# A change to a kernel

A Trainium2 kernel in raw Bass. Each change is traced through the code before it is run; then its result is given, and at the end why.

## The inputs

The reference program's inputs, by name, type and shape:

~~~text
L0_attn_a_x: float32 [4, 2048, 256]
L0_attn_a_Wq: float32 [256, 256]
L0_attn_a_bq: float32 [256]
L0_attn_a_Wk: float32 [256, 256]
L0_attn_a_bk: float32 [256]
L0_attn_a_Wv: float32 [256, 256]
L0_attn_a_bv: float32 [256]
L0_attn_a_Wo: float32 [256, 256]
L0_attn_a_bo: float32 [256]
L0_attn_b_W_KQV: float32 [768, 256]
L0_attn_b_W_O: float32 [256, 256]
L0_ffn_scores: float32 [1024, 8]
L0_ffn_expert_weights: float32 [1024, 2]
L0_ffn_expert_indices: int32 [1024, 2]
L0_ffn_w1: float32 [8, 256, 1024]
L0_ffn_w2: float32 [8, 1024, 256]
L0_ffn_bias: float32 [256]
~~~

## The kernel

This version passes the check below. Parts that the changes do not touch are left out, as marked.

~~~python
from contextlib import ExitStack
import numpy as np
import concourse.bass as bass
from concourse import mybir
F32 = mybir.dt.float32
BF16 = mybir.dt.bfloat16
I32 = mybir.dt.int32
ALU = mybir.AluOpType
ACT = mybir.ActivationFunctionType
AX_X = mybir.AxisListType.X
P = 128
B, L, D = 4, 2048, 256
H, DH = 16, 16
KD = D // P
TT = L // P
QW = 512
NQ = L // QW
E, FF, TOPK = 8, 1024, 2
FT = 1024
NFT = FT // P
NF = FF // P
EPS = 1e-5
MASKED = -1e30
LOWEST = -3.0e38
SLOTS = 4
GROUP = 4
NPART = 6
Q_PARTS = (0, 0, 0, 1, 1, 2)
K_PARTS = (0, 1, 2, 0, 1, 0)
POS = 12
UNITS = sum(4 * (qt + 1) for qt in range(NQ))
BLOCKS = sum(4 * (qt + 1) for qt in range(NQ))
LOADS = 2 * NPART
CONSTS = 16 * 13
BLOCK = [(qt, kb, max(0, P * (kb - 4 * qt))) for qt in reversed(range(NQ)) for kb in range(4 * qt + 4)]
UNIT = [(qb, kc, QW if kc < qt else P * (qb - 4 * qt + 1))
        for qt in reversed(range(NQ)) for qb in range(4 * qt, 4 * qt + 4) for kc in range(qt + 1)]
HI_UNITS = sum(1 for qb, _, _ in UNIT if qb >= TT // 2)
LO, HI = -1, -2
LO_STEP, HI_STEP = 5, 32
FIRST_LO = next(n for n, x in enumerate(BLOCK) if x[0] == 1)
def stream(with_next):
    return [([n] if with_next else []) + ([LO] if n == LO_STEP else []) +
            ([HI] if with_next and n == HI_STEP else []) for n in range(BLOCKS)]
FIRST_STREAM = list(range(UNITS)) + [HI]
ITEMS = UNITS + 2
MBANKS = 3
assert ITEMS % MBANKS == 0
LAST_GROUP = {3: 3, 6: 2, 8: 1, 9: 0}
FIRST_GROUP = {0: 3, 4: 2, 7: 1, 9: 0}
GROUPS = BLOCKS // 4
ROT = 8
PV_LAG = 6
SUM_STEP, TURN_STEP = 5, 7
ACC_STEP = {19: 3, 31: 2, 39: 1}
def steps_of(h):
    return [(0, n) for n in range(ROT, BLOCKS)] + [(1, n) for n in range(ROT)]
def projections():
    seq = [("q", u) for u in range(2 * NQ)] + [("v", t) for t in range(TT // 2)]
    rest = [x for i in range(TT // 2) for x in (("v", TT // 2 + i), ("q", 2 * NQ + i))]
    done = 0
    for i, x in enumerate(rest):
        seq.append(x)
        while done < len(FIRST_STREAM) * (i + 1) // len(rest):
            seq.append(("m", done))
            done += 1
    return seq
PROJECTIONS = projections()
JOBS = [x for x in PROJECTIONS if x[0] != "m"]
def build(nc, x_in, w_a, wo_a, bqk_a, bv_a, bo_a, w_b, wo_b, cos_t, sin_t, q_pos, k_pos, ones_rows,
          ident_in, mask_in, sel_in, e_w, e_idx, w1, w2, fbias, out):
    x_a = nc.dram_tensor("x_after_a", (B * L, D), F32, kind="Internal").ap()
    x_raw = nc.dram_tensor("x_before_ffn", (B * FT, D), F32, kind="Internal").ap()
    with ExitStack() as ctx:
        def sb(name, shape, dt=F32):
            return ctx.enter_context(nc.sbuf_tensor(name, shape, dt))
        def sem(name):
            return ctx.enter_context(nc.semaphore(name))
        xb = sb("xb", [P, TT, D])
        xn = sb("xn", [P, TT, D])
        xT_f = sb("xT", [P, KD * L])
        parts_f = sb("parts", [P, 12 * L // 2])
# ... lines 83 to 119 left out
        oh = xT_f[:, :].rearrange("p (t d) -> p t d", d=D)
        parts = parts_f[:, :].bitcast(BF16).rearrange("p (a n) -> p a n", n=L)
        stacks = stack_f[:, :].bitcast(BF16).rearrange("p (a n) -> p a n", n=L)
        qf, res, rot1, rot2 = (probs[:, 2 * i:2 * i + 2, :] for i in range(4))
        epick = probs[:, 0, 0:E * NFT * TOPK].rearrange("p (e t k) -> p e t k", e=E, t=NFT)
        o_t = acc_sb[:, :, 0:D]
        staged = parts_f[:, 6 * L // 2:6 * L // 2 + TT * D].rearrange("p (t d) -> p t d", d=D)
        w1_sb = stack_f[:, 0:2 * KD * FF].rearrange("p (s k f) -> p s k f", s=2, k=KD)
        w2_sb = stack_f[:, 2 * KD * FF:].rearrange("p (s f d) -> p s f d", s=2, f=NF)
        hid = parts_f[:, 0:2 * NF * QW].rearrange("p (s f n) -> p s f n", s=2, f=NF)
        facc = v_all[:, 0:NFT, :]
        def part(proj, half, i):
            return parts[:, (half * 2 + proj) * 3 + i, :]
        def q_stack(s):
            return stacks[:, 2 * s, :]
        def k_stack(s):
            return stacks[:, 2 * s + 1, :]
        ps_s = ctx.enter_context(nc.psum_tensor("ps_s", [P, 3, QW], F32))
        ps_m = ctx.enter_context(nc.psum_tensor("ps_m", [P, MBANKS, QW], F32))
        ps_acc = ctx.enter_context(nc.psum_tensor("ps_acc", [P, QW], F32))
        ps_o = ctx.enter_context(nc.psum_tensor("ps_o", [P, QW], F32))
        c_ps = [ps_m[:, i, 0:P // 2].bitcast(BF16) for i in range(MBANKS)]
        def ring(i):
            return (ps_s[:, 0, :], ps_s[:, 1, :], ps_s[:, 2, :], ps_acc[:, :])[i % 4]
        def s_bank(j, n):
            return (n + j) % 3, (1, 4, 4)[n] if j == 0 and n < 3 else 3
        passed = sem("passed")
        consts_in = sem("consts_in")
        weights_in = sem("weights_in")
        xb_in = sem("xb_in")
        xn_in = sem("xn_in")
        x_stored = sem("x_stored")
        ones_in = sem("ones_in")
        q_scaled = sem("q_scaled")
# ... lines 154 to 161 left out
        xn_turned = sem("xn_turned")
# ... lines 163 to 171 left out
        qk_split = sem("qk_split")
# ... lines 173 to 180 left out
        acc_out = sem("acc_out")
        sum_mm = sem("sum_mm")
# ... lines 183 to 185 left out
        o_norm = sem("o_norm")
        stack_free = sem("stack_free")
# ... lines 188 to 195 left out
        ew_in = [sem("ew_in0"), sem("ew_in1")]
        h_mm = sem("h_mm")
        gelu_out = sem("gelu_out")
        fy_mm = sem("fy_mm")
        fy_added = sem("fy_added")
# ... lines 201 to 203 left out
        def upto(per, ly, b16, n, more=0):
            return b16 * per + (per * (ly * B * H + n) + more)
        def item_count(ly, hb, h, at):
            if h is None:
                return upto(ITEMS, ly, hb, 0, at)
            return upto(ITEMS, ly, hb, h, len(FIRST_STREAM) + at)
        def turned(ly, b16, n):
            return b16 + (ly * (B * TT + NFT) + n)
        def item_at(more, n):
            return sum(len(x) for x in stream(more)[:n])
        def freed(ly, b16, kind, i):
            return ((res_out, rotated)[ly] if kind == "q" else v_ready,
                    b16 + (i + 1 if ly and kind == "q" else ly * B * TT + i + 1))
        block = ctx.enter_context(nc.Block())
        @block.sync
        def _(sp):
# ... lines 220 to 225 left out
            def weights(ly):
                w, w_o = ((w_a, wo_a), (w_b, wo_b))[ly]
                n = w.shape[1]
                sp.dma_start(wqkv[:, :, 0:n], w.rearrange("(k p) n -> p k n", p=P)).then_inc(weights_in, 16)
                sp.dma_start(wo[:, :, :], w_o.rearrange("(k p) n -> p k n", p=P)).then_inc(weights_in, 16)
                for s in range(SLOTS):
                    sp.dma_start(k_stack(s)[c_row[ly]:c_row[ly] + 3, :], ones_rows).then_inc(ones_in, 16)
            def load_stack(ly, b16, h):
                s = h % SLOTS
                half, r = h // 8, 16 * (h % 8)
                sp.wait_ge(stack_free, upto(1, ly, b16, h, 1))
                sp.sem_inc(passed, 1)
                if h % 8 == 0:
                    sp.wait_ge(qk_split, upto(1, ly, b16, 8 * half + 8))
                for stack, source, proj in ((q_stack(s), Q_PARTS, 0), (k_stack(s), K_PARTS, 1)):
                    for g, i in enumerate(source):
                        to = prod_row[ly] + 16 * g
                        sp.dma_start(stack[to:to + 16, :], part(proj, half, i)[r:r + 16, :]).then_inc(stack_in[s], 16)
                if ly == 0:
                    sp.dma_start(q_stack(s)[0:POS, :], q_pos[h]).then_inc(stack_in[s], 16)
                    sp.dma_start(k_stack(s)[0:POS, :], k_pos[h]).then_inc(stack_in[s], 16)
            def load_rows(ly, b16, h, g):
                s = h % SLOTS
                first = (TT // 2 * P, 0)[g]
                if g:
                    before = item_count(ly, b16, h, LO_STEP + 1 if h + 1 < H else 0)
                elif h == 0:
                    before = item_count(ly, b16, None, UNITS)
                else:
                    before = item_count(ly, b16, h - 1, HI_STEP + 2)
                sp.wait_ge(item_used, before + 1)
                for i in range(3):
                    row = q_stack(s)[c_row[ly] + i:c_row[ly] + i + 1, first:first + TT // 2 * P]
                    sp.dma_start(row, crow[TT // 2 * i:TT // 2 * (i + 1), g, :]).then_inc(rows_in[g][s], 16)
            def rows_of(x, b, n=TT):
                return x.rearrange("(b t p) d -> p b t d", p=P, t=n)[:, bass.ds(b, 1), :, :]\
                    .rearrange("p o t d -> p (o t) d")
            stored = 32 * B + 16
            def batch(ly, b, last):
                b16 = b * TT
                x_from = (x_in, x_a)[ly]
                for h in range(3):
                    load_stack(ly, b16, h)
                load_rows(ly, b16, 0, 0)
                load_rows(ly, b16, 0, 1)
                sp.wait_ge(x_stored, b * 32 + (ly * stored + 1))
                sp.sem_inc(passed, 1)
                sp.dma_start(xb[:, :, :], rows_of(x_from, b)).then_inc(xb_in, 16)
                sp.wait_ge(xn_turned, turned(ly, b16, TT))
                sp.sem_inc(passed, 1)
                if last:
                    sp.dma_start(xn[:, 0:NFT, :], rows_of(x_raw, 0, NFT)).then_inc(xn_in, 16)
                else:
                    sp.dma_start(xn[:, :, :], rows_of(x_from, b + 1)).then_inc(xn_in, 16)
                for h in range(H):
                    if h + 3 < H:
                        load_stack(ly, b16, h + 3)
                    if h + 1 < H:
                        load_rows(ly, b16, h + 1, 0)
                        load_rows(ly, b16, h + 1, 1)
                sp.wait_ge((x_ready, y_added)[ly], upto(1, ly, b16, TT))
                sp.sem_inc(passed, 1)
                sp.dma_start(rows_of(x_raw, b, NFT), xb[:, 0:NFT, :]).then_inc(x_stored, 16)
                sp.wait_ge(x_staged, upto(1, ly, b16, TT))
                sp.sem_inc(passed, 1)
                sp.dma_start(rows_of((x_a, out)[ly], b), staged).then_inc(x_stored, 16)
            for ly in range(2):
                weights(ly)
                sp.dma_start(xn[:, :, :], rows_of((x_in, x_a)[ly], 0)).then_inc(xn_in, 16)
                with sp.Fori(0, B - 1) as b:
                    batch(ly, b, False)
                batch(ly, B - 1, True)
                sp.wait_ge(x_stored, ly * stored + 32 * B + 1)
                sp.dma_start(xb[:, 0:NFT, :], rows_of(x_raw, 0, NFT)).then_inc(xb_in, 16)
                with sp.Fori(0, E // 2) as ep:
                    for s in range(2):
                        sp.wait_ge(fy_mm, ly * E * NFT + ep * 2 * NFT + s * NFT + 1)
                        sp.sem_inc(passed, 1)
                        sp.dma_start(w1_sb[:, s, :, :], w1[bass.ds(2 * ep + s, 1), :, :]
                                     .rearrange("o (k p) f -> p (o k) f", p=P)).then_inc(ew_in[s], 16)
                        sp.dma_start(w2_sb[:, s, :, :], w2[bass.ds(2 * ep + s, 1), :, :]
                                     .rearrange("o (f p) d -> p (o f) d", p=P)).then_inc(ew_in[s], 16)
                sp.wait_ge(ffn_out, (ly + 1) * NFT)
                to = (x_a, out)[ly][0:FT, :].rearrange("(t p) d -> p t d", p=P)
                sp.dma_start(to, xb[:, 0:NFT, :]).then_inc(x_stored, 16)
                sp.wait_ge(x_stored, (ly + 1) * stored + 1)
        @block.gpsimd
        def _(pool):
            pool.memset(v_head[:, :, :, :], 1.0).then_inc(pool_step, 1)
            pool.memset(zeros[:, :], 0.0).then_inc(pool_step, 1)
# ... lines 316 to 318 left out
            def copy_v_head(slot, h):
                pool.sem_inc(passed, 1)
                pool.tensor_copy(v_head[:, slot, :, 0:DH], v_all[:, :, bass.ds(DH * h, DH)])\
                    .then_inc(v_head_ready, 1)
            def split_max(ly, hb, h, g):
                cols = (slice(TT // 2, TT), slice(0, TT // 2))[g]
                pool.wait_ge(m_ready, upto(2, ly, hb, h, g + 1))
                pool.sem_inc(passed, 1)
                pool.tensor_copy(cpart[:, g, 0, :], negmax[:, cols]).then_inc(pool_step, 1)
                pool.wait_ge(pool_step, upto(2 * per_group, ly, hb, h, steps + g * per_group + 1))
                pool.tensor_tensor(cres[:, g, :], negmax[:, cols], cpart[:, g, 0, :], ALU.subtract)\
                    .then_inc(pool_step, 1)
                pool.wait_ge(pool_step, upto(2 * per_group, ly, hb, h, steps + g * per_group + 2))
                pool.sem_inc(passed, 1)
                pool.tensor_copy(cpart[:, g, 1, :], cres[:, g, :]).then_inc(pool_step, 1)
                pool.wait_ge(pool_step, upto(2 * per_group, ly, hb, h, steps + g * per_group + 3))
                pool.tensor_tensor(cpart[:, g, 2, :], cres[:, g, :], cpart[:, g, 1, :], ALU.subtract)\
                    .then_inc(c_ready, 1)
            def head(ly, hb, h, slot, col_head):
                split_max(ly, hb, h, 0)
                split_max(ly, hb, h, 1)
                copy_v_head(slot, col_head)
            for ly in range(2):
                with pool.Fori(0, B) as b:
                    b16 = b * TT
                    for u in range(4 * NQ):
# ... lines 345 to 349 left out
                                .then_inc(roped, 1)
                        else:
                            half, proj, n = u // 8, u // 4 % 2, u % 4
                            p2, p3 = (part(proj, half, i)[:, n * QW:(n + 1) * QW] for i in (1, 2))
                            pool.wait_ge(part2_out, upto(1, ly, b16, u + 1))
                            pool.tensor_tensor(p3, res[:, u % 2, :], p2, ALU.subtract).then_inc(qk_split, 1)
                    split_max(ly, b16, 0, 0)
                    pool.wait_ge(v_ready, upto(1, ly, b16, TT))
                    copy_v_head(0, 0)
                    split_max(ly, b16, 0, 1)
                    with pool.Fori(0, (H - 2) // 2) as i:
                        hb = b16 + 2 * i
                        for j in range(2):
                            head(ly, hb, j + 1, (j + 1) % 2, 2 * i + j + 1)
                    head(ly, b16, H - 1, (H - 1) % 2, H - 1)
                    for t in range(TT):
                        pool.wait_ge((x_ready, y_added)[ly], upto(1, ly, b16, t + 1))
                        pool.tensor_tensor(staged[:, t, :], xb[:, t, :], fb_bc[:, :], ALU.add).then_inc(x_staged, 1)
                pool.wait_ge(xb_in, 16 * (ly + 1) * (B + 1))
                done = steps + (ly + 1) * 2 * B * H * per_group
                for t in range(NFT):
                    pool.wait_ge(fy_added, (ly + 1) * E * NFT)
                    pool.tensor_tensor(xb[:, t, :], xb[:, t, :], facc[:, t, :], ALU.add).then_inc(pool_step, 1)
                for t in range(NFT):
                    pool.wait_ge(pool_step, done + t + 1)
                    pool.tensor_tensor(xb[:, t, :], xb[:, t, :], fb_bc[:, :], ALU.add).then_inc(ffn_out, 1)
                steps += NFT
        @block.scalar
        def _(act):
            def turn_out(ly, b16, n):
                for t in range(n):
                    act.wait_ge(xn_turned, turned(ly, b16, t + 1))
                    act.activation(xT[:, :, t * P:(t + 1) * P],
                                   ps_m[:, t % MBANKS, 0:D].rearrange("p (k n) -> p k n", k=KD), ACT.Copy)\
                        .then_inc(xT_ready, 1)
            def std(norm):
                act.wait_ge(var_ready, norm + 1)
                act.activation(sd[:, :], vpe[:, :], ACT.Sqrt).then_inc(sd_ready, 1)
            def acc_evac(ly, hb, h, qt):
                act.wait_ge(pv_mm, upto(GROUPS, ly, hb, h, {3: 4, 2: 7, 1: 9, 0: 10}[qt]))
                if qt == NQ - 1:
                    act.wait_ge(sum_mm, upto(1, ly, hb, h, 1))
                act.activation(acc_sb[:, qt, :], ps_acc[:, :], ACT.Copy).then_inc(acc_out, 1)
            def exp_block(ly, hb, h, j, n, opening):
                qt, kb, q0 = BLOCK[n]
                act.wait_ge(s_mm, upto(BLOCKS, ly, hb, h, n + 1))
                if not opening:
                    act.wait_ge(pv_mm, upto(GROUPS, ly, hb, h, n // 4 - 1))
                act.activation(probs[:, n % 8, 0:QW - q0], ps_s[:, s_bank(j, n)[0], q0:QW], ACT.Exp)\
                    .then_inc(exp_done, 1)
            def head(ly, hb, h, j, more, after):
                for dh, n in steps_of(h):
# ... lines 402 to 409 left out
                    if dh and n == SUM_STEP + 1:
                        act.wait_ge(sum_mm, upto(1, ly, hb, h, 2))
                        act.activation(osum[:, :], ps_o[:, :], ACT.Copy).then_inc(sum_out, 1)
            def place(u, i):
                half, proj, n = u // 8, u // 4 % 2, u % 4
                return part(proj, half, i)[:, n * QW:(n + 1) * QW]
            def part1(ly, b16, u):
                half, proj = u // 8, u // 4 % 2
                if u == 2 * NQ:
                    act.wait_ge(x_stored, b16 * 2 + (ly * (32 * B + 16) + 1))
                if ly == 0:
                    act.wait_ge(qk_mm, upto(1, ly, b16, u + 1))
                    act.activation(place(u, 0), ring(JOBS.index(("q", u))), ACT.Identity,
                                   bias=bqk[:, proj, half:half + 1]).then_inc(part1_out, 1)
                else:
                    act.wait_ge(roped, b16 + (u + 1))
                    act.activation(place(u, 0), qf[:, u % 2, :], ACT.Copy).then_inc(part1_out, 1)
            def part2(ly, b16, u):
                act.wait_ge(res_out, upto(1, ly, b16, u + 1))
                act.activation(place(u, 1), res[:, u % 2, :], ACT.Copy).then_inc(part2_out, 1)
            act.wait_ge(consts_in, CONSTS)
            act.activation(bqk[:, 0, :], bqk[:, 0, :], ACT.Copy, scale=DH ** -0.5).then_inc(q_scaled, 1)
            for ly in range(2):
                act.wait_ge(weights_in, 32 * (ly + 1))
                for at in ((0,), (0, 3 * D))[ly]:
                    act.activation(wqkv[:, :, at:at + D], wqkv[:, :, at:at + D], ACT.Copy, scale=DH ** -0.5)\
                        .then_inc(q_scaled, 1)
                if ly == 0:
                    act.wait_ge(q_scaled, 1)
                std(ly * (B + 1))
                with act.Fori(0, B) as b:
                    b16 = b * TT
                    turn_out(ly, b16, TT)
                    for kind, i in PROJECTIONS:
                        if kind == "v" and ly:
                            act.wait_ge(v_mm, upto(1, ly, b16, i + 1))
# ... lines 446 to 451 left out
                                part2(ly, b16, i - ly - 1)
                            if i % (2 * NQ) == 2 * NQ - 1:
                                for k in range(i - ly + 1, i + 1):
                                    part2(ly, b16, k - 1)
                                    part1(ly, b16, k)
                                part2(ly, b16, i)
                    for n in range(ROT):
                        exp_block(ly, b16, 0, 0, n, True)
                    with act.Fori(0, H // GROUP - 1) as i:
                        hb = b16 + GROUP * i
                        for j in range(GROUP):
                            head(ly, hb, j, j, True, None)
                    for j in range(GROUP):
                        h = H - GROUP + j
                        head(ly, b16, h, j, h + 1 < H, b + (ly * (B + 1) + 1))
                    for t in range(TT):
                        act.wait_ge(ot_mm, upto(1, ly, b16, t + 1))
                        if t >= 4:
                            act.wait_ge(y_mm, upto(1, ly, b16, t - 3))
                        act.activation(o_t[:, t % 4, :], ps_m[:, t % MBANKS, 0:D], ACT.Copy).then_inc(ot_out, 1)
                turn_out(ly, B * TT, NFT)
                with act.Fori(0, E // 2) as ep:
                    for s in range(2):
                        for n in range(2):
                            step = ep * 4 + (ly * E * 2 + 2 * s + n)
                            act.wait_ge(fy_mm, step * 4 + NFT + 1 - 4)
                            for f in range(NF):
                                act.wait_ge(h_mm, step * NF + f + 1)
                                act.activation(hid[:, n, f, :], ring(f), ACT.Gelu).then_inc(gelu_out, 1)
        @block.tensor
        def _(pe):
            pe.wait_ge(consts_in, CONSTS)
            pe.wait_ge(pool_step, 2)
            pe.sem_inc(stack_free, SLOTS)
            for done in (acc_out, sum_mm, o_norm, x_stored):
                pe.sem_inc(done, 1)
            def turn_xn(ly, b16, n):
                for t in range(n):
                    pe.wait_ge(xn_ready, b16 + (ly * (B + 1) * TT + t + 1))
                    if t >= MBANKS:
                        pe.wait_ge(xT_ready, turned(ly, b16, t - MBANKS + 1))
                    for k in range(KD):
                        mm = pe.transpose(ps_m[:, t % MBANKS, k * P:(k + 1) * P], xn[:, t, k * P:(k + 1) * P],
                                          identf[:, :])
                    mm.then_inc(xn_turned, 1)
            def project(ly, b16, job):
                kind, i = JOBS[job]
# ... lines 499 to 501 left out
                if kind == "v":
                    to = ring(job * (1, 2)[ly])
                    for k in range(KD):
                        mm = pe.matmul(to[:, 0:D], xT[:, k, i * P:(i + 1) * P], wqkv[:, k, 2 * D:3 * D],
                                       start=(k == 0), stop=(k == KD - 1))
                    mm.then_inc(v_mm, 1)
                    return
                half, proj, n = i // 8, i // 4 % 2, i % 4
# ... lines 510 to 512 left out
                for bank, at in outs:
                    at += half * P
                    for k in range(KD):
                        mm = pe.matmul(ring(bank), wqkv[:, k, at:at + P], xT[:, k, n * QW:(n + 1) * QW],
                                       start=(k == 0), stop=(k == KD - 1))
                mm.then_inc(qk_mm, 1)
            def item(ly, hb, h, at, what, slot):
                before = item_count(ly, hb, h, at)
# ... lines 521 to 525 left out
                if h is not None or at >= MBANKS:
                    pe.wait_ge(item_used, before - MBANKS + 1)
                if what in (LO, HI):
                    pe.transpose(c_ps[bank][0:3 * TT // 2, :], cpart[:, g, :, :].rearrange("p i t -> p (i t)"),
# ... lines 530 to 537 left out
            def stack_count(ly, hb, h, slot):
                per_a, per_b = 16 * (LOADS + 2), 16 * LOADS
                per = (per_a, per_b)[ly]
                before = per_a * B * (H // SLOTS) if ly else 0
                return hb * (per // SLOTS) + (before + per // SLOTS * (h - slot) + per)
            def rows_count(ly, hb, h, slot):
                per = 16 * 3
                return hb * (per // SLOTS) + per // SLOTS * (ly * B * H + h - slot + SLOTS)
            def scores(ly, hb, h, n, slot, opening):
# ... lines 547 to 557 left out
                if kb >= 4 * qt:
                    mm = pe.matmul(ps_s[:, bank, q0:q0 + P], identb[:, :], early[:, :], start=False, stop=True,
                                   skip_group_check=True)
                mm.then_inc(s_mm, 1)
            def times_v(ly, hb, h, g, slot):
                fresh = g in FIRST_GROUP
                if fresh:
                    pe.wait_ge(acc_out, upto(NQ, ly, hb, h, NQ - FIRST_GROUP[g]))
                if g == GROUPS - 1:
                    pe.matmul(ps_acc[:, :], zeros[0:P // 2, :], q_stack(slot)[0:P // 2, 0:QW], start=True, stop=False,
                              skip_group_check=True).then_inc(stack_free, 1)
                    fresh = False
                pe.wait_ge(exp_done, upto(BLOCKS, ly, hb, h, 4 * g + 4))
# ... lines 571 to 576 left out
                for r, tile, lo, hi in pieces:
                    n = 4 * g + r
                    _, kb, q0 = BLOCK[n]
                    mm = pe.matmul(ps_acc[32 * tile:32 * tile + 32, lo:hi], v_head[:, slot % 2, kb, :],
                                   probs[:, n % 8, lo - q0:hi - q0], start=fresh, stop=g in LAST_GROUP,
                                   skip_group_check=True)
                mm.then_inc(pv_mm, 1)
            def sum_up(ly, hb, h):
                pe.wait_ge(acc_out, upto(NQ, ly, hb, h, NQ + 1))
                pe.wait_ge(o_norm, upto(1, ly, hb, h, 1))
                for qt in range(NQ):
                    mm = pe.matmul(ps_o[32 * qt:32 * qt + 32, :], sel[:, :], acc_sb[:, qt, :], start=True, stop=True)
                mm.then_inc(sum_mm, 1)
            def turn_sum(ly, hb, h):
                pe.wait_ge(sum_out, upto(1, ly, hb, h, 1))
                for c in range(4):
                    mm = pe.transpose(ps_o[:, c * P:(c + 1) * P], osum[:, c * P:(c + 1) * P], identf[:, :])
                mm.then_inc(o_mm, 1)
            def one_block(ly, hb, h, n, slot, more, opening):
                scores(ly, hb, h, n, slot, opening)
                at = item_at(more, n)
                for what in stream(more)[n]:
                    item(ly, hb, h, at, what, (slot + 1) % SLOTS)
                    at += 1
                if n >= PV_LAG and (n - PV_LAG) % 4 == 0:
                    times_v(ly, hb, h, (n - PV_LAG) // 4, slot)
# ... lines 603 to 615 left out
            for ly in range(2):
                pe.wait_ge(weights_in, 32 * (ly + 1))
                pe.wait_ge(q_scaled, (2, 4)[ly])
                pe.wait_ge(ones_in, 16 * SLOTS * (ly + 1))
                with pe.Fori(0, B) as b:
                    b16 = b * TT
# ... lines 622 to 637 left out
                    for j in range(GROUP):
                        h = H - GROUP + j
                        head(ly, b16, h, j, h + 1 < H, h + 2 < H)
                    pe.wait_ge(o_norm, upto(1, ly, b16, H, 1))
                    for t in range(TT + 2):
                        if t < TT:
                            if t >= MBANKS:
                                pe.wait_ge(ot_out, upto(1, ly, b16, t - MBANKS + 1))
                            for k in range(KD):
                                mm = pe.transpose(ps_m[:, t % MBANKS, k * P:(k + 1) * P], oh[:, t, k * P:(k + 1) * P],
                                                  identf[:, :])
                            mm.then_inc(ot_mm, 1)
                        if t >= 2:
                            pe.wait_ge(ot_out, upto(1, ly, b16, t - 1))
                            if t - 2 >= 4:
                                pe.wait_ge(y_added, upto(1, ly, b16, t - 5))
                            for k in range(KD):
                                mm = pe.matmul(ring(t - 2)[:, 0:D], o_t[:, (t - 2) % 4, k * P:(k + 1) * P],
                                               wo[:, k, :], start=(k == 0), stop=(k == KD - 1))
                            mm.then_inc(y_mm, 1)
                    pe.wait_ge(y_added, upto(1, ly, b16, TT))
                turn_xn(ly, B * TT, NFT)
                pe.wait_ge(xT_ready, turned(ly, B * TT, NFT))
                if ly == 0:
                    pe.sem_inc(fy_mm, NFT + 1)
                with pe.Fori(0, E // 2) as ep:
                    for s in range(2):
                        pe.wait_ge(ew_in[s], 32 * (ly * (E // 2) + ep + 1))
                        for n in range(2):
                            step = ep * 4 + (ly * E * 2 + 2 * s + n)
                            for f in range(NF):
                                if f >= 4:
                                    pe.wait_ge(gelu_out, step * NF + f - 3)
                                for k in range(KD):
                                    mm = pe.matmul(ring(f), w1_sb[:, s, k, f * P:(f + 1) * P],
                                                   xT[:, k, n * QW:(n + 1) * QW], start=(k == 0), stop=(k == KD - 1))
                                mm.then_inc(h_mm, 1)
                            pe.wait_ge(gelu_out, step * NF + NF)
                            for t in range(4):
                                if t >= 2:
                                    pe.wait_ge(fy_added, step * 4 + t - 1)
                                for f in range(NF):
                                    mm = pe.matmul(ps_m[:, t % 2, 0:D], hid[:, n, f, t * P:(t + 1) * P],
                                                   w2_sb[:, s, f, :], start=(f == 0), stop=(f == NF - 1))
                                mm.then_inc(fy_mm, 1)
                            pe.wait_ge(fy_added, step * 4 + 4)
        @block.vector
        def _(dve):
            dve.memset(part_max[:, :, :], LOWEST).then_inc(dve_step, 1)
            dve.wait_ge(consts_in, CONSTS)
            dve.tensor_copy(eixf[:, :, :], eix[:, :, :]).then_inc(dve_step, 1)
            dve.wait_ge(dve_step, 2)
# ... lines 690 to 696 left out
            ln_steps = 6
            def norm(nth):
                def base(k):
                    return nth * ln_steps + (setup_steps + k)
                dve.wait_ge(xn_in, nth * 16 + 16)
                for t in range(TT):
                    mm = dve.bn_stats(stats[:, t, :], xn[:, t, :])
                mm.then_inc(dve_step, 1)
                dve.wait_ge(dve_step, base(1))
                dve.sem_inc(passed, 1)
                for t in range(TT):
                    mm = dve.bn_aggr(mv[:, t, :], stats[:, t, :])
                mm.then_inc(dve_step, 1)
                dve.wait_ge(dve_step, base(2))
                dve.tensor_scalar_add(vpe[:, :], mv[:, :, 1], EPS).then_inc(var_ready, 1)
                dve.wait_ge(sd_ready, nth + 1)
                dve.reciprocal(r0[:, :], sd[:, :]).then_inc(dve_step, 1)
                dve.wait_ge(dve_step, base(3))
                dve.tensor_tensor(r1[:, :], r0[:, :], r0[:, :], ALU.mult).then_inc(dve_step, 1)
                dve.wait_ge(dve_step, base(4))
                dve.tensor_tensor(r1[:, :], r1[:, :], vpe[:, :], ALU.mult).then_inc(dve_step, 1)
                dve.wait_ge(dve_step, base(5))
                dve.tensor_scalar(r1[:, :], r1[:, :], -0.5, 1.5, ALU.mult, ALU.add).then_inc(dve_step, 1)
                dve.wait_ge(dve_step, base(6))
                dve.tensor_tensor(rstd[:, :], r0[:, :], r1[:, :], ALU.mult).then_inc(rstd_out, 1)
                dve.wait_ge(rstd_out, nth + 1)
                for t in range(TT):
                    dve.tensor_scalar(xn[:, t, :], xn[:, t, :], mv[:, t, 0:1], rstd[:, t:t + 1],
                                      ALU.subtract, ALU.mult).then_inc(xn_ready, 1)
            def use_item(ly, hb, h, at, what):
                before = item_count(ly, hb, h, at)
                bank = (len(FIRST_STREAM) * (h is not None) + at) % MBANKS
                dve.wait_ge(item_mm, before + 1)
                if what in (LO, HI):
                    g = (1, 0)[what == HI]
# ... lines 732 to 738 left out
                else:
                    dve.reduce_max(part_max[:, qb, kc:kc + 1], ps_m[:, bank, 0:w], AX_X).then_inc(item_used, 1)
                if what + 1 in (HI_UNITS, UNITS):
                    g = (HI_UNITS, UNITS).index(what + 1)
                    cols = (slice(TT // 2, TT), slice(0, TT // 2))[g]
                    dve.wait_ge(item_used, before + 1)
                    dve.tensor_reduce(negmax[:, cols], part_max[:, cols, :], AX_X, ALU.max, negate=True)\
                        .then_inc(m_ready, 1)
            def beside(ly, hb, h, more, n):
                at = item_at(more, n)
                for what in stream(more)[n]:
                    use_item(ly, hb, h, at, what)
                    at += 1
            def normalise(ly, hb, h, col):
                o = ps_o[:, :].rearrange("p (c q d) -> p q c d", c=4, q=NQ)
                dve.wait_ge(o_mm, upto(1, ly, hb, h, 1))
                dve.reciprocal(recip[:, :, :], o[:, :, :, DH]).then_inc(recip_out, 1)
                dve.wait_ge(recip_out, upto(1, ly, hb, h, 1))
                dve.tensor_tensor(oh[:, :, bass.ds(col, DH)].rearrange("p (q c) d -> p q c d", c=4), o[:, :, :, 0:DH],
                                  recip[:, :, :].rearrange("p q (c o) -> p q c o", o=1).broadcast_to([P, NQ, 4, DH]),
                                  ALU.mult).then_inc(o_norm, 1)
            def head(ly, hb, h, more, more2, col, nth):
                if not more:
                    for n in range(ROT, BLOCKS):
                        beside(ly, hb, h, more, n)
                    norm(nth)
                for dh, n in steps_of(h):
                    if dh and more:
                        beside(ly, hb, h + 1, more2, n)
                    if not dh and more:
                        beside(ly, hb, h, more, n)
                normalise(ly, hb, h, col)
            def rotate(b16, u):
                n = u % 4
                cols = slice(n * QW, (n + 1) * QW)
                job = JOBS.index(("q", u))
                dve.wait_ge(qk_mm, upto(1, 1, b16, u + 1))
                if u >= 2:
                    dve.wait_ge(roped, b16 + (u - 1))
                dve.tensor_tensor(rot1[:, u % 2, :], ring(2 * job), cosb[:, cols], ALU.mult)
                dve.tensor_tensor(rot2[:, u % 2, :], ring(2 * job + 1), sinb[:, cols], ALU.mult).then_inc(rotated, 1)
            def place(u, i):
                half, proj, n = u // 8, u // 4 % 2, u % 4
                return part(proj, half, i)[:, n * QW:(n + 1) * QW]
            def rest(ly, b16, u):
                half, proj = u // 8, u // 4 % 2
                dve.wait_ge(part1_out, upto(1, ly, b16, u + 1))
                if u >= 2:
                    dve.wait_ge(qk_split, upto(1, ly, b16, u - 1))
                if ly == 0:
                    dve.scalar_tensor_tensor(out=res[:, u % 2, :], in0=ring(JOBS.index(("q", u))),
                                             scalar=bqk[:, proj, half:half + 1], in1=place(u, 0),
                                             op0=ALU.add, op1=ALU.subtract).then_inc(res_out, 1)
                else:
                    dve.tensor_tensor(res[:, u % 2, :], qf[:, u % 2, :], place(u, 0), ALU.subtract)\
                        .then_inc(res_out, 1)
            def part3(b16, u):
                dve.wait_ge(part2_out, upto(1, 1, b16, u + 1))
                dve.tensor_tensor(place(u, 2), res[:, u % 2, :], place(u, 1), ALU.subtract).then_inc(qk_split, 1)
            for ly in range(2):
                norm(ly * (B + 1))
                with dve.Fori(0, B) as b:
                    b16 = b * TT
                    for kind, i in PROJECTIONS:
                        if kind == "m":
                            use_item(ly, b16, None, i, FIRST_STREAM[i])
                        elif kind == "v" and ly == 0:
                            dve.wait_ge(v_mm, upto(1, ly, b16, i + 1))
# ... lines 807 to 826 left out
                    for h in range(H - GROUP, H):
                        head(ly, b16, h, h + 1 < H, h + 2 < H, DH * h, b + (ly * (B + 1) + 1))
                    dve.wait_ge(xb_in, 16 * (b + 1) + 16 * ly * (B + 1))
                    for t in range(TT + 1):
                        if t < TT:
                            dve.wait_ge(y_mm, upto(1, ly, b16, t + 1))
                            dve.tensor_tensor(xb[:, t, :], xb[:, t, :], ring(t)[:, 0:D], ALU.add)\
                                .then_inc(y_added, 1)
                        if ly == 0 and t >= 1:
                            dve.wait_ge(y_added, upto(1, ly, b16, t))
                            dve.tensor_tensor(xb[:, t - 1, :], xb[:, t - 1, :], bo_bc, ALU.add)\
                                .then_inc(x_ready, 1)
                dve.memset(facc, 0.0).then_inc(facc_zero, 1)
                dve.wait_ge(facc_zero, ly + 1)
                with dve.Fori(0, E // 2) as ep:
                    for s in range(2):
                        for n in range(2):
                            step = ep * 4 + (ly * E * 2 + 2 * s + n)
                            for t in range(4):
                                tile = 4 * n + t
                                dve.wait_ge(fy_mm, step * 4 + t + NFT + 2)
                                dve.scalar_tensor_tensor(out=facc[:, tile, :], in0=ps_m[:, t % 2, 0:D],
                                                         scalar=wtok[:, bass.ds(2 * ep + s, 1), tile],
                                                         in1=facc[:, tile, :], op0=ALU.mult, op1=ALU.add)\
                                    .then_inc(fy_added, 1)
def kernel(**inputs):
    import ml_dtypes
    import concourse.bacc as bacc
    from concourse.bass_utils import run_bass_kernel_spmd as run
    bf = ml_dtypes.bfloat16
    g = {k: np.asarray(v) for k, v in inputs.items()}
    x = g["L0_attn_a_x"].reshape(B * L, D)
    w_a = np.concatenate([g["L0_attn_a_Wq"].T, g["L0_attn_a_Wk"].T, g["L0_attn_a_Wv"].T], axis=1)
    kqv = g["L0_attn_b_W_KQV"]
    wk, wq, wv = kqv[0:D], kqv[D:2 * D], kqv[2 * D:]
    swap = np.arange(D) ^ 1
    w_b = np.concatenate([wq.T, wk.T, wv.T, wq[swap].T, wk[swap].T], axis=1)
    bqk = np.stack([g["L0_attn_a_bq"].reshape(KD, P).T, g["L0_attn_a_bk"].reshape(KD, P).T], axis=1)
    pos = np.arange(L)
    inv = (1.0 / np.float32(10000.0) ** (np.arange(0, DH, 2, dtype=np.float32) / np.float32(DH))).astype(np.float32)
    freqs = (pos.astype(np.float32)[:, None] * inv[None, :]).astype(np.float32)
# ... lines 868 to 894 left out
    def rows(v):
        return np.ascontiguousarray(np.broadcast_to(v[None, :], (P, D)))
# ... lines 897 to 906 left out
    for name, a in arrays.items():
        a = np.ascontiguousarray(a)
        maps[name + "_dram"] = a
        aps[name] = nc.dram_tensor(name + "_dram", a.shape, mybir.dt.from_np(a.dtype), kind="ExternalInput").ap()
    aps["ident_in"] = (aps.pop("ident_f"), aps.pop("ident_b"))
    aps["mask_in"] = (aps.pop("late_keys"), aps.pop("early_queries"))
    aps["out"] = nc.dram_tensor("out_dram", (B * L, D), F32, kind="ExternalOutput").ap()
    build(nc, **aps)
    res = run(nc, [maps], core_ids=[0])
    return res.results[0]["out_dram"].reshape(B, L, D)
~~~

## The check

Each version is built for the chip and then run in the instruction-level simulator with its race detector on. The run must end, and the outputs must be finite and agree with the reference within bounds. A version can fail by a data race, a semaphore race, a deadlock, NaN or inf, wrong values, a read of memory that it has not written, or a refusal by the build. The simulator fills memory that was never written with NaN and refuses most reads of bytes that still belong to an earlier tile.

## Change 1, to the kernel above

~~~diff
--- before.py
+++ after.py
@@ -19,6 +19,7 @@
 FT = 1024
 NFT = FT // P
 NF = FF // P
+ROUTED = 2
 EPS = 1e-5
 MASKED = -1e30
 LOWEST = -3.0e38
@@ -42,7 +43,8 @@
 def stream(with_next):
     return [([n] if with_next else []) + ([LO] if n == LO_STEP else []) +
             ([HI] if with_next and n == HI_STEP else []) for n in range(BLOCKS)]
-FIRST_STREAM = list(range(UNITS)) + [HI]
+FIRST_HI = 36
+FIRST_STREAM = list(range(FIRST_HI)) + [HI] + list(range(FIRST_HI, UNITS))
 ITEMS = UNITS + 2
 MBANKS = 3
 assert ITEMS % MBANKS == 0
@@ -123,7 +125,7 @@
         qf, res, rot1, rot2 = (probs[:, 2 * i:2 * i + 2, :] for i in range(4))
         epick = probs[:, 0, 0:E * NFT * TOPK].rearrange("p (e t k) -> p e t k", e=E, t=NFT)
         o_t = acc_sb[:, :, 0:D]
-        staged = parts_f[:, 6 * L // 2:6 * L // 2 + TT * D].rearrange("p (t d) -> p t d", d=D)
+        staged = parts_f[:, 12 * L // 2 - TT * D:].rearrange("p (t d) -> p t d", d=D)
         w1_sb = stack_f[:, 0:2 * KD * FF].rearrange("p (s k f) -> p s k f", s=2, k=KD)
         w2_sb = stack_f[:, 2 * KD * FF:].rearrange("p (s f d) -> p s f d", s=2, f=NF)
         hid = parts_f[:, 0:2 * NF * QW].rearrange("p (s f n) -> p s f n", s=2, f=NF)
@@ -141,6 +143,8 @@
         c_ps = [ps_m[:, i, 0:P // 2].bitcast(BF16) for i in range(MBANKS)]
         def ring(i):
             return (ps_s[:, 0, :], ps_s[:, 1, :], ps_s[:, 2, :], ps_acc[:, :])[i % 4]
+        def y_bank(t):
+            return (ps_m[:, 0, 0:D], ps_m[:, 1, 0:D], ps_m[:, 2, 0:D], ps_o[:, 0:D])[t]
         def s_bank(j, n):
             return (n + j) % 3, (1, 4, 4)[n] if j == 0 and n < 3 else 3
         passed = sem("passed")
@@ -250,7 +254,7 @@
                 if g:
                     before = item_count(ly, b16, h, LO_STEP + 1 if h + 1 < H else 0)
                 elif h == 0:
-                    before = item_count(ly, b16, None, UNITS)
+                    before = item_count(ly, b16, None, FIRST_HI)
                 else:
                     before = item_count(ly, b16, h - 1, HI_STEP + 2)
                 sp.wait_ge(item_used, before + 1)
@@ -260,6 +264,11 @@
             def rows_of(x, b, n=TT):
                 return x.rearrange("(b t p) d -> p b t d", p=P, t=n)[:, bass.ds(b, 1), :, :]\
                     .rearrange("p o t d -> p (o t) d")
+            def expert_weights(e, s):
+                sp.dma_start(w1_sb[:, s, :, :], w1[bass.ds(e, 1), :, :]
+                             .rearrange("o (k p) f -> p (o k) f", p=P)).then_inc(ew_in[s], 16)
+                sp.dma_start(w2_sb[:, s, :, :], w2[bass.ds(e, 1), :, :]
+                             .rearrange("o (f p) d -> p (o f) d", p=P)).then_inc(ew_in[s], 16)
             stored = 32 * B + 16
             def batch(ly, b, last):
                 b16 = b * TT
@@ -274,7 +283,7 @@
                 sp.wait_ge(xn_turned, turned(ly, b16, TT))
                 sp.sem_inc(passed, 1)
                 if last:
-                    sp.dma_start(xn[:, 0:NFT, :], rows_of(x_raw, 0, NFT)).then_inc(xn_in, 16)
+                    sp.dma_start(xn[:, 0:NFT, :], rows_of(x_raw, ROUTED, NFT)).then_inc(xn_in, 16)
                 else:
                     sp.dma_start(xn[:, :, :], rows_of(x_from, b + 1)).then_inc(xn_in, 16)
                 for h in range(H):
@@ -283,6 +292,10 @@
                     if h + 1 < H:
                         load_rows(ly, b16, h + 1, 0)
                         load_rows(ly, b16, h + 1, 1)
+                if last:
+                    sp.wait_ge(stack_free, upto(1, ly, b16, H, SLOTS))
+                    expert_weights(0, 0)
+                    expert_weights(1, 1)
                 sp.wait_ge((x_ready, y_added)[ly], upto(1, ly, b16, TT))
                 sp.sem_inc(passed, 1)
                 sp.dma_start(rows_of(x_raw, b, NFT), xb[:, 0:NFT, :]).then_inc(x_stored, 16)
@@ -291,22 +304,23 @@
                 sp.dma_start(rows_of((x_a, out)[ly], b), staged).then_inc(x_stored, 16)
             for ly in range(2):
                 weights(ly)
-                sp.dma_start(xn[:, :, :], rows_of((x_in, x_a)[ly], 0)).then_inc(xn_in, 16)
+                if ly == 0:
+                    sp.dma_start(xn[:, :, :], rows_of(x_in, 0)).then_inc(xn_in, 16)
                 with sp.Fori(0, B - 1) as b:
                     batch(ly, b, False)
                 batch(ly, B - 1, True)
                 sp.wait_ge(x_stored, ly * stored + 32 * B + 1)
-                sp.dma_start(xb[:, 0:NFT, :], rows_of(x_raw, 0, NFT)).then_inc(xb_in, 16)
-                with sp.Fori(0, E // 2) as ep:
+                sp.dma_start(xb[:, 0:NFT, :], rows_of(x_raw, ROUTED, NFT)).then_inc(xb_in, 16)
+                if ly == 0:
+                    sp.wait_ge(xn_turned, B * TT + NFT)
+                    sp.dma_start(xn[:, :, :], rows_of(x_a, 0)).then_inc(xn_in, 16)
+                with sp.Fori(1, E // 2) as ep:
                     for s in range(2):
-                        sp.wait_ge(fy_mm, ly * E * NFT + ep * 2 * NFT + s * NFT + 1)
+                        sp.wait_ge(fy_mm, ly * E * NFT + ep * 2 * NFT + (s - 1) * NFT)
                         sp.sem_inc(passed, 1)
-                        sp.dma_start(w1_sb[:, s, :, :], w1[bass.ds(2 * ep + s, 1), :, :]
-                                     .rearrange("o (k p) f -> p (o k) f", p=P)).then_inc(ew_in[s], 16)
-                        sp.dma_start(w2_sb[:, s, :, :], w2[bass.ds(2 * ep + s, 1), :, :]
-                                     .rearrange("o (f p) d -> p (o f) d", p=P)).then_inc(ew_in[s], 16)
+                        expert_weights(2 * ep + s, s)
                 sp.wait_ge(ffn_out, (ly + 1) * NFT)
-                to = (x_a, out)[ly][0:FT, :].rearrange("(t p) d -> p t d", p=P)
+                to = (x_a, out)[ly][ROUTED * L:ROUTED * L + FT, :].rearrange("(t p) d -> p t d", p=P)
                 sp.dma_start(to, xb[:, 0:NFT, :]).then_inc(x_stored, 16)
                 sp.wait_ge(x_stored, (ly + 1) * stored + 1)
         @block.gpsimd
@@ -353,7 +367,8 @@
                             p2, p3 = (part(proj, half, i)[:, n * QW:(n + 1) * QW] for i in (1, 2))
                             pool.wait_ge(part2_out, upto(1, ly, b16, u + 1))
                             pool.tensor_tensor(p3, res[:, u % 2, :], p2, ALU.subtract).then_inc(qk_split, 1)
-                    split_max(ly, b16, 0, 0)
+                        if u == 13:
+                            split_max(ly, b16, 0, 0)
                     pool.wait_ge(v_ready, upto(1, ly, b16, TT))
                     copy_v_head(0, 0)
                     split_max(ly, b16, 0, 1)
@@ -368,7 +383,7 @@
                 pool.wait_ge(xb_in, 16 * (ly + 1) * (B + 1))
                 done = steps + (ly + 1) * 2 * B * H * per_group
                 for t in range(NFT):
-                    pool.wait_ge(fy_added, (ly + 1) * E * NFT)
+                    pool.wait_ge(fy_added, (ly + 1) * E * NFT + 1)
                     pool.tensor_tensor(xb[:, t, :], xb[:, t, :], facc[:, t, :], ALU.add).then_inc(pool_step, 1)
                 for t in range(NFT):
                     pool.wait_ge(pool_step, done + t + 1)
@@ -436,7 +451,8 @@
                         .then_inc(q_scaled, 1)
                 if ly == 0:
                     act.wait_ge(q_scaled, 1)
-                std(ly * (B + 1))
+                if ly == 0:
+                    std(0)
                 with act.Fori(0, B) as b:
                     b16 = b * TT
                     turn_out(ly, b16, TT)
@@ -455,6 +471,7 @@
                                     part2(ly, b16, k - 1)
                                     part1(ly, b16, k)
                                 part2(ly, b16, i)
+                    act.wait_ge(qk_split, upto(1, ly, b16, TT))
                     for n in range(ROT):
                         exp_block(ly, b16, 0, 0, n, True)
                     with act.Fori(0, H // GROUP - 1) as i:
@@ -470,11 +487,12 @@
                             act.wait_ge(y_mm, upto(1, ly, b16, t - 3))
                         act.activation(o_t[:, t % 4, :], ps_m[:, t % MBANKS, 0:D], ACT.Copy).then_inc(ot_out, 1)
                 turn_out(ly, B * TT, NFT)
+                if ly == 0:
+                    std(B + 1)
                 with act.Fori(0, E // 2) as ep:
                     for s in range(2):
                         for n in range(2):
                             step = ep * 4 + (ly * E * 2 + 2 * s + n)
-                            act.wait_ge(fy_mm, step * 4 + NFT + 1 - 4)
                             for f in range(NF):
                                 act.wait_ge(h_mm, step * NF + f + 1)
                                 act.activation(hid[:, n, f, :], ring(f), ACT.Gelu).then_inc(gelu_out, 1)
@@ -483,7 +501,7 @@
             pe.wait_ge(consts_in, CONSTS)
             pe.wait_ge(pool_step, 2)
             pe.sem_inc(stack_free, SLOTS)
-            for done in (acc_out, sum_mm, o_norm, x_stored):
+            for done in (acc_out, sum_mm, o_norm, x_stored, fy_added):
                 pe.sem_inc(done, 1)
             def turn_xn(ly, b16, n):
                 for t in range(n):
@@ -658,8 +676,6 @@
                     pe.wait_ge(y_added, upto(1, ly, b16, TT))
                 turn_xn(ly, B * TT, NFT)
                 pe.wait_ge(xT_ready, turned(ly, B * TT, NFT))
-                if ly == 0:
-                    pe.sem_inc(fy_mm, NFT + 1)
                 with pe.Fori(0, E // 2) as ep:
                     for s in range(2):
                         pe.wait_ge(ew_in[s], 32 * (ly * (E // 2) + ep + 1))
@@ -672,15 +688,15 @@
                                     mm = pe.matmul(ring(f), w1_sb[:, s, k, f * P:(f + 1) * P],
                                                    xT[:, k, n * QW:(n + 1) * QW], start=(k == 0), stop=(k == KD - 1))
                                 mm.then_inc(h_mm, 1)
-                            pe.wait_ge(gelu_out, step * NF + NF)
+                            pe.wait_ge(fy_added, step * 4 + 1)
                             for t in range(4):
-                                if t >= 2:
-                                    pe.wait_ge(fy_added, step * 4 + t - 1)
                                 for f in range(NF):
-                                    mm = pe.matmul(ps_m[:, t % 2, 0:D], hid[:, n, f, t * P:(t + 1) * P],
+                                    if t == 0:
+                                        pe.wait_ge(gelu_out, step * NF + f + 1)
+                                    mm = pe.matmul(y_bank(t), hid[:, n, f, t * P:(t + 1) * P],
                                                    w2_sb[:, s, f, :], start=(f == 0), stop=(f == NF - 1))
                                 mm.then_inc(fy_mm, 1)
-                            pe.wait_ge(fy_added, step * 4 + 4)
+                pe.wait_ge(fy_added, (ly + 1) * E * NFT + 1)
         @block.vector
         def _(dve):
             dve.memset(part_max[:, :, :], LOWEST).then_inc(dve_step, 1)
@@ -795,8 +811,8 @@
             def part3(b16, u):
                 dve.wait_ge(part2_out, upto(1, 1, b16, u + 1))
                 dve.tensor_tensor(place(u, 2), res[:, u % 2, :], place(u, 1), ALU.subtract).then_inc(qk_split, 1)
+            norm(0)
             for ly in range(2):
-                norm(ly * (B + 1))
                 with dve.Fori(0, B) as b:
                     b16 = b * TT
                     for kind, i in PROJECTIONS:
@@ -838,14 +854,16 @@
                                 .then_inc(x_ready, 1)
                 dve.memset(facc, 0.0).then_inc(facc_zero, 1)
                 dve.wait_ge(facc_zero, ly + 1)
+                if ly == 0:
+                    norm(B + 1)
                 with dve.Fori(0, E // 2) as ep:
                     for s in range(2):
                         for n in range(2):
                             step = ep * 4 + (ly * E * 2 + 2 * s + n)
                             for t in range(4):
                                 tile = 4 * n + t
-                                dve.wait_ge(fy_mm, step * 4 + t + NFT + 2)
-                                dve.scalar_tensor_tensor(out=facc[:, tile, :], in0=ps_m[:, t % 2, 0:D],
+                                dve.wait_ge(fy_mm, step * 4 + t + 1)
+                                dve.scalar_tensor_tensor(out=facc[:, tile, :], in0=y_bank(t),
                                                          scalar=wtok[:, bass.ds(2 * ep + s, 1), tile],
                                                          in1=facc[:, tile, :], op0=ALU.mult, op1=ALU.add)\
                                     .then_inc(fy_added, 1)
@@ -855,7 +873,7 @@
     from concourse.bass_utils import run_bass_kernel_spmd as run
     bf = ml_dtypes.bfloat16
     g = {k: np.asarray(v) for k, v in inputs.items()}
-    x = g["L0_attn_a_x"].reshape(B * L, D)
+    x = np.roll(g["L0_attn_a_x"], ROUTED, axis=0).reshape(B * L, D)
     w_a = np.concatenate([g["L0_attn_a_Wq"].T, g["L0_attn_a_Wk"].T, g["L0_attn_a_Wv"].T], axis=1)
     kqv = g["L0_attn_b_W_KQV"]
     wk, wq, wv = kqv[0:D], kqv[D:2 * D], kqv[2 * D:]
@@ -913,4 +931,4 @@
     aps["out"] = nc.dram_tensor("out_dram", (B * L, D), F32, kind="ExternalOutput").ap()
     build(nc, **aps)
     res = run(nc, [maps], core_ids=[0])
-    return res.results[0]["out_dram"].reshape(B, L, D)
+    return np.roll(res.results[0]["out_dram"].reshape(B, L, D), -ROUTED, axis=0)
~~~

### Trace

1. Hunks in order.
 - `FIRST_HI = 36`: the HI transpose moves from index 40 to 36 of `FIRST_STREAM`, which stays 41 long.
 - `staged` moves to the last 4096 floats of `parts_f`.
 - `y_bank`: ps_m 0, 1, 2 and ps_o.
 - `load_rows` for h = 0 waits on item 36.
 - `expert_weights`, preloaded in the last batch into `stack_f` after a `stack_free` wait.
 - `x_raw` rows taken at batch `ROUTED`; the layer-1 `xn` load is issued early; the SP weight loop starts at 1 with new `fy_mm` counts; the FFN store goes to batch 2.
 - Pool `split_max(…,0,0)` moves to u == 13; its `fy_added` count gains 1.
 - ACT: `std` moves, a `qk_split` wait appears, a `fy_mm` wait goes.
 - PE: `fy_added` seeded with 1, `fy_mm` no longer seeded, FFN waits rewritten.
 - DVE: `norm(0)` and `norm(B + 1)` move; `fy_mm` counts change.
 - Host: roll by 2, and back.

2. HI order. UNIT holds 16 + 12 entries for qb >= 8, so HI_UNITS = 28 and UNITS = 40. After rest job i, `41 * (i + 1) // 16` items are placed: i = 10 gives 28, i = 13 gives 35, i = 14 gives 38, i = 15 gives 41. Unit 27 follows v13, before q13 (i = 11). HI at 36 follows v15, before q15 (i = 15).

3. Can HI deadlock? Pool runs `split_max` after u = 13. In layer 0 that u needs `part2_out` 14. ACT calls `part2(ly, b16, i - ly - 1)`, so part2(13) goes with q14, which is i = 13 and is issued on PE before HI. In layer 1, u = 13 needs the rope of q13 (i = 11), also before HI. `m_ready` comes from unit 27, earlier still. The bodies of the DVE dispatch and of `item` are left out; the printed lags put nothing of q15 ahead of HI.

4. Item counts. First stream 41, then fifteen heads of 42, then LO alone: 41 + 630 + 1 = 672 = 16 * 42. `load_rows` waits for `item_count(…, 36) + 1`, that is 37 uses, the HI itself. The DVE bank `at % 3` is 0 at 36, and units carry `what`, so unit 36 at index 37 still reads `UNIT[36]`. Pool's `pool_step` sequence keeps its order, since the u loop increments only `roped` or `qk_split`.

5. What did the late HI protect? `qf, res, rot1, rot2` are views of `probs`. Rows formerly arrived only after every Pool u. The new `act.wait_ge(qk_split, upto(1, ly, b16, TT))` asks for 16 splits per batch, which is 4 * NQ; it stands before the first `exp_block`, so all reads of `res` are over. In layer 1 the rope reads precede those splits. That use is closed.

6. A second dependence: head 0's scores write ps_s, which is also `ring`. Could they now overtake a projection's reader? In layer 0 q15 is job 31, ring 3, ps_acc; its first `times_v` write follows `exp_done`, hence the `qk_split` wait. q14 is in ps_s 1 and v15 in ps_s 2; item 40 on PE waits for the use of item 37, which DVE places after both jobs. In layer 1 q15 uses rings 62 and 63, ps_s 2 and ps_acc. Block n = 0 issues item 41, which waits for the use of item 38, behind q15 in DVE's order; n = 2 is the first to write bank 2. The early HI does not order ACT's copy of v15: Pool's u = 13 does not need it, Pool's `v_ready` wait comes after `split_max(…,0,0)`, and DVE uses HI before q15. So its order lies in unprinted lines (`scores`, 622 to 637), which the change leaves alone.

7. `staged`: 12288 - 4096 = 8192, so floats 8192 to 12287. `hid` takes 2 * 8 * 512 = 8192 floats from 0. No overlap remains. `staged` covers parts 8 to 11, all half 1; the first half-1 write, u == 8, waits on `x_stored` for the previous batch's stores. This also answers one purpose of the removed ACT wait.

8. The other purpose: may ACT overwrite `hid[n]` while PE reads it? ACT waits `h_mm` for `step * NF + f + 1`. The matmul that posts it stands on PE after the `fy` matmuls of step - 2, and the Trainium skill states that MATMULs start and complete in program order. Closed.

9. FFN PSUM. Step 0 waits `fy_added` >= 1, the seed; step 1 needs 5, exactly the four adds; step 15 needs 61; layer 1 starts at step 16 with 65. Every y bank has been read before it is rewritten, and the four banks differ. ps_o was last read by `normalise`, and PE waits `o_norm` for H before the FFN. For ring reuse, step s waits `gelu_out` up to f = 7 during t = 0, so rings 0 to 3 are empty at step s + 1. After layer 0 PE waits 65 before `turn_xn` uses ps_m; after layer 1 it waits 129. DVE's `step * 4 + t + 1` starts at 1 with `fy_mm` unseeded. Pool's count 65 is 64 adds plus the seed.

10. Expert weights. w1 and w2 fill `stack_f`, 8192 floats. The preload waits 48 + 16 + 4 = 68 in layer 0 and 132 in layer 1: all heads plus the seed. The last `stack_free` is posted by a PE matmul placed after the head's scores. In the loop, ep = 1, s = 0 waits 8 (expert 0 done), s = 1 waits 16, and ep = 3, s = 1 waits 48 (experts 0 to 5). Each slot gets 4 loads of 32 per layer, as `32 * (ly * 4 + ep + 1)` asks.

11. Early `xn`. Loads in layer 0: 1 + 3 + 1, then the sixth; `norm(5)` waits 96. SP waits `xn_turned` 72, the last FFN transpose. Could DVE still be writing `xn[:, 8:16]` from norm(4)? That norm precedes DVE's x updates in its program, and SP had already waited for those. SP waits `x_stored` 129 first, so x_a batch 0 is in DRAM. Neither PE's FFN transposes nor ACT's `turn_out` needs norm(5), and ACT's `std(5)` follows `turn_out`, so there is no cycle. Layer 1's norms run 6 to 9, and the last waits 160 = 10 loads.

12. Can layer 1 start while Pool still reads `facc` (v_all)? PE and ACT wait `weights_in` 64, which SP issues after the FFN store lands, after `ffn_out`. Ordered.

13. Roll: new batch 2 is old batch 0. `x_raw` batch 2 is read in batch 3 after `x_stored` 97, which covers batches 0 to 2. The FFN store goes to batch 2 in both layers, and the host rolls back by 2.

14. No fault follows from a printed line. The riskiest new access is head 0's scores against projection banks once HI is early; the item waits close the changed cases, with the layer-1 v15 order resting on unchanged hidden code. The forecast is a pass, the residual risk being a PSUM race there.

Verdict before the run: it passes the check (chance of passing: 79 in 100).

### Result

The version passed the check.

## Why change 1 passed

A near version failed with a data race:

~~~text
RaceCondition: Single-core race (core 0)
WRITE(parts) without proper synchronization with prior op READ(parts) that updates x_stored to 273, but this WRITE only waited on x_stored >= 241. The prior op is SDMA packets on HWDGE queue of SP (qSPDynamicHW) engines 0,1,2,3,4,5,6,7,8,9,10,11,12,13,14,15 (#2512 on engine 0).
Prior Instruction I-1905 :  SP DMACopy out=[dt.float32@out_dram_set+1572864:[[256, 128], [32768, 16], [1, 256]]] in=[dt.float32@parts_set+6144:[[12288, 128], [256, 16], [1, 256]]] queue=qSPDynamicHW mode=Copy oob_is_err=True cce_op=AluOpType.bypass single_packet=False ant_dge_precooked=True  update:S[x_stored]+=16
[cut]
~~~

From that version to this one:

~~~diff
--- before.py
+++ after.py
@@ -126,5 +126,5 @@
         epick = probs[:, 0, 0:E * NFT * TOPK].rearrange("p (e t k) -> p e t k", e=E, t=NFT)
         o_t = acc_sb[:, :, 0:D]
-        staged = parts_f[:, 6 * L // 2:6 * L // 2 + TT * D].rearrange("p (t d) -> p t d", d=D)
+        staged = parts_f[:, 12 * L // 2 - TT * D:].rearrange("p (t d) -> p t d", d=D)
         w1_sb = stack_f[:, 0:2 * KD * FF].rearrange("p (s k f) -> p s k f", s=2, k=KD)
         w2_sb = stack_f[:, 2 * KD * FF:].rearrange("p (s f d) -> p s f d", s=2, f=NF)
~~~

It could break where `hid` meets `staged` in `parts_f`. `hid` is `parts_f[:, 0:2 * NF * QW]`, floats 0 to 8191. The passing line `parts_f[:, 12 * L // 2 - TT * D:]` puts `staged` at 8192 to 12287, so the two never meet.

The near version had `staged` at 6144 to 10239. Its message names the store from `parts_set+6144` that brings `x_stored` to 273: layer 1, batch 3 (144 + 128 + 1). The writer is cut; likely it is ACT's Gelu into `hid`, from `n` = 1, `f` = 4 on. Its known bound of 241 matches ACT's wait in `part1` at `u == 2 * NQ` (96 + 144 + 1).

In the kernel before the change the same overlap was safe. In layer 1 SP waited for 273 before it loaded that layer's expert weights, PE waited on `ew_in`, and ACT on `h_mm`. The early `expert_weights(0, 0)` and `expert_weights(1, 1)` precede that store, so the chain is gone. Layer 0 likely stayed clean because ACT's `std(B + 1)` waits for the `var_ready` that `norm(B + 1)` posts, and SP issues that norm's load after waiting for 129.

Rule, from the message: an engine's write to bytes that a DMA reads must be ordered behind that DMA's completion, for example by a wait for that DMA's semaphore. A write to bytes that a plain DMA does not read needs no wait for that DMA's read.

The trace in hindsight. Step 7 decided it: 8192 against a `hid` that ends at 8191. Its last words, "This also answers one purpose of the removed ACT wait", are false. That wait asked for 5 and 9 at layer 0's first two steps, which the seed of 9 met, and 69 and 73 at layer 1's, where `fy_mm` already stood at 73; the second of the two steps is the first to write `hid` at `n` = 1. It never ordered `staged`; SP's `x_stored` wait before the expert loads did. Step 10 counted the preload correctly but did not name this lost chain. Step 14 ranked head 0's scores as riskiest; the near run points to `hid` over `staged`. Steps 3 and 6 rest partly on left-out lines. The result settles for the simulator the layer-1 v15 doubt and the early HI; the chip was not run.

To carry over. When a weight load is moved ahead of a store, list which later writes were ordered behind that store only through the load's old wait, and check that their bytes no longer overlap what the store reads.
